# A change to a kernel

A Trainium2 kernel in Tile for eight cores. Each change is traced through the code before it is run; then its result is given, and at the end why.

## The inputs

From the reference program:

~~~python
kernel_name = 'mk_seq_postln_d1_jaxref_r8_2afdf5'
~~~

The reference program's inputs, by name, type and shape, before any split over the cores:

~~~text
L0_attn_mu: bfloat16 [4, 1024, 128]
L0_attn_Wq: bfloat16 [128, 128]
L0_attn_bq: bfloat16 [128]
L0_attn_Wk: bfloat16 [128, 128]
L0_attn_bk: bfloat16 [128]
L0_attn_Wv: bfloat16 [128, 128]
L0_attn_bv: bfloat16 [128]
L0_attn_Wm1: bfloat16 [256, 128]
L0_attn_bm1: bfloat16 [128]
L0_attn_Wm2: bfloat16 [128, 128]
L0_attn_bm2: bfloat16 [128]
L0_attn_Wo: bfloat16 [256, 128]
L0_attn_bo: bfloat16 [128]
L0_ffn_norm_scale: bfloat16 [128]
L0_ffn_w_router: bfloat16 [8, 128]
L0_ffn_w_up: bfloat16 [8, 512, 128]
L0_ffn_w_down: bfloat16 [8, 128, 256]
~~~

## The kernel

This version passes the check below.

~~~python
import numpy as np
import concourse.bass as bass
import concourse.tile as tile
from concourse import mybir
F32 = mybir.dt.float32
BF = mybir.dt.bfloat16
ALU = mybir.AluOpType
AF = mybir.ActivationFunctionType
SCALE = 1.0 / float(np.sqrt(128.0))
NEG = -1.0e30
EIGHT = ("core_a", "core_b", "hbm")
GROUP = [list(range(8))]
def input_shard_spec():
    return {
        "L0_attn_mu": (("core_a", "core_b"), None, None),
        "L0_ffn_w_up": (EIGHT, None, None),
        "L0_ffn_w_down": (EIGHT, None, None),
    }
def kernel(tc, ins, outs):
    nc = tc.nc
    out = outs[0]
    pid = nc.tensor.partition_id()
    h = nc.tensor.snap(pid % 2)
    mu = ins["L0_attn_mu"]
    A = lambda n: ins["L0_attn_" + n]
    Fi = lambda n: ins["L0_ffn_" + n]
    with (
        tc.sbuf_pool(name="const", bufs=1) as cp,
        tc.sbuf_pool(name="work", bufs=2) as wp,
        tc.sbuf_pool(name="work4", bufs=4) as wp4,
        tc.psum_pool(name="ps2", bufs=2) as ps2,
        tc.psum_pool(name="ps1", bufs=1) as ps1,
        tc.manual_schedule(),
    ):
        sp, pe, act, dve, pool = nc.sync, nc.tensor, nc.scalar, nc.vector, nc.gpsimd
        ct = lambda name, shape, dt=BF: cp.tile(shape, dt, name=name)
        rot = [0, 1, 2, 3]
        def mm(name, shape, dt=F32, b=None):
            if b is None:
                b = rot.pop(0)
                rot.append(b)
            return ps1.tile(shape, dt, name=name, tag=f"b{b}")
        def off(w):
            a = {0: 2, 1: 515, 2: 1, 3: 514, 4: 0}[w]
            return a + h * 514 if w % 2 == 0 else a - h * 513
        offs = [pe.snap(off(w)) for w in range(5)]
        offs_hi = [pe.snap(off(w) + 256) for w in range(5)]
        off_hi = offs_hi[0]
        moff = pe.snap(1 - h)
        mu_sb = ct("mu_sb", [128, 4, 2, 128])
        wq, wk, wv, wm2 = (ct(n, [128, 128]) for n in ("wq", "wk", "wv", "wm2"))
        wm1, wo = ct("wm1", [128, 2, 128]), ct("wo", [128, 2, 128])
        wup, wdn = ct("wup", [128, 2, 2, 128]), ct("wdn", [128, 256])
        wr, bo_row = ct("wr", [8, 128]), ct("bo_row", [1, 128])
        col = {n: ct("col_" + n, [128, 1]) for n in ("bq", "bm1", "bm2", "bv", "ns")}
        as_col = lambda v: v[:].rearrange("(p o) -> p o", o=1)
        mu_v = mu[0].rearrange("(B p r) d -> p B r d", p=128, r=2)
        sp.dma_start(out=mu_sb[:, 2:4], in_=mu_v[:, 2:4])
        sp.dma_start(out=wq[:], in_=A("Wq")[:, :])
        sp.dma_start(out=wk[:], in_=A("Wk")[:, :])
        sp.dma_start(out=mu_sb[:, 0:2], in_=mu_v[:, 0:2])
        sp.dma_start(out=wv[:], in_=A("Wv")[:, :])
        sp.dma_start(out=wm2[:], in_=A("Wm2")[:, :])
        sp.dma_start(out=wo[:], in_=A("Wo").rearrange("(t p) d -> p t d", p=128))
        sp.dma_start(out=bo_row[:], in_=A("bo")[:].rearrange("(o d) -> o d", o=1))
        sp.dma_start(out=wup[:], in_=Fi("w_up")[0].rearrange("(g p c) d -> p g c d", g=2, c=2))
        sp.dma_start(out=wdn[:], in_=Fi("w_down")[0])
        sp.dma_start(out=wm1[:], in_=A("Wm1").rearrange("(t p) d -> p t d", p=128))
        sp.dma_start(out=wr[:], in_=Fi("w_router")[:, :])
        junk = ct("junk", [128, 640])
        dve.memset(junk[:], 0.0)
        act.preload_act_table_set("exp_and_others")
        ident = ct("ident", [128, 128])
        pool.memset(ident[:], 0.0)
        pool.affine_select(out=ident[:], in_=ident[:], compare_op=ALU.not_equal, fill=1.0,
                           base=0, pattern=[[-1, 128]], channel_multiplier=1)
        X = ct("X", [128, 2 * 514])
        Xv = X[:].rearrange("d (r c) -> d r c", r=2)
        pool.memset(Xv[:, :, 0:2], 0.0)
        pool.dma_start(out=col["bq"][:], in_=as_col(A("bq")))
        pool.dma_start(out=col["bm2"][:], in_=as_col(A("bm2")))
        pool.dma_start(out=col["bv"][:], in_=as_col(A("bv")))
        f_ns = ct("f_ns", [128, 1], F32)
        mask = ct("mask", [128, 129])
        pool.memset(mask[:], 0.0)
        pool.affine_select(out=mask[:], in_=mask[:], compare_op=ALU.is_ge, fill=NEG,
                           base=0, pattern=[[-1, 129]], channel_multiplier=1)
        pool.dma_start(out=col["ns"][:], in_=as_col(Fi("norm_scale")))
        pool.dma_start(out=col["bm1"][:], in_=as_col(A("bm1")))
        mh = ct("mh", [128, 2, 1], F32)
        pool.memset(mh[:], -0.5)
        vp = ct("vp", [128, 2, 4, 129])
        pool.memset(vp[:, :, :, 128:129], 1.0)
        ones = ct("ones", [1, 128])
        pool.memset(ones[:], 1.0)
        pool.tensor_copy(f_ns[:], col["ns"][:])
        def warm(n, ap, first=0, cols=512):
            for _ in range(n):
                pe.matmul(ap[:, 0:cols], junk[:, bass.ds(first, 128)], junk[:, 0:cols], start=True, stop=True, skip_group_check=True)
        jt = mm("junkp", [128, 512])
        warm(1, jt[:], h)
        warm(1, jt[:])
        def mu_T(half):
            t = mm("tp", [128, 2, 256], BF)
            for r in range(2):
                for B in range(2):
                    pe.transpose(t[:, r, 128 * B : 128 * B + 128], mu_sb[:, 2 * half + B, r], ident[:])
            dve.tensor_copy(Xv[:, :, 2 + 256 * half : 258 + 256 * half], t[:])
        mu_T(1)
        wqkT, M, bqk, q2 = ct("wqkT", [128, 2, 128]), ct("M", [128, 128]), ct("bqk", [128, 1], F32), ct("q2", [128, 512])
        tk = mm("tp", [128, 2, 128], BF)
        pe.transpose(tk[:, 0], wq[:], ident[:])
        pe.transpose(tk[:, 1], wk[:], ident[:])
        act.copy(wqkT[:], tk[:])
        Mp = mm("Mp", [128, 512])
        warm(1, Mp[:], cols=256)
        mu_T(0)
        pe.matmul(Mp[:, 0:128], wqkT[:, 0], wqkT[:, 1], start=True, stop=True)
        pe.matmul(Mp[:, 128:129], wqkT[:, 1], col["bq"][:], start=True, stop=True)
        act.copy(M[:], Mp[:, 0:128])
        dve.tensor_copy(bqk[:], Mp[:, 128:129])
        def qmm(half):
            cs = slice(256 * half, 256 * half + 256)
            qp = mm("qp", [128, 256])
            warm(half, qp[:], cols=256)
            pe.matmul(qp[:], M[:], X[:, bass.ds(off_hi if half else offs[0], 256)], start=True, stop=True)
            if not half:
                act.activation(q2[:, cs], qp[:], AF.Identity, bias=bqk[:])
            else:
                dve.tensor_scalar(q2[:, cs], qp[:], bqk[:], None, ALU.add)
        S, M8, NM, EX, P, PT = {}, {}, {}, {}, {}, {}
        def scores(j):
            K = 128 * (j + 1)
            s = ps2.tile([128, 2, 512], F32, name="s") if j >= 2 else mm("s1", [128, 2, 256], b=2 - j)
            S[j] = s[:, :, 0:K]
            lq = q2[:, 128 * j : 128 * j + 128]
            for r in range(2):
                pe.matmul(s[:, r, 0:K], lq, Xv[:, r, 2 : 2 + K], start=(j >= 2 or r == 0), stop=False, skip_group_check=True)
                m_ap = mask[:, 0:128] if r == 0 else mask[:, bass.ds(moff, 128)]
                pe.matmul(s[:, r, K - 128 : K], ident[:], m_ap, start=False, stop=True, skip_group_check=True)
        def top8(j):
            M8[j] = wp4.tile([128, 8], F32, name="m8")
            dve.max(M8[j][:], S[j])
            NM[j] = wp4.tile([128, 1], F32, name="nm")
            dve.tensor_scalar(NM[j][:], M8[j][:, 0:1], -SCALE, None, ALU.mult)
        def expo(j):
            EX[j] = wp4.tile([128, 2, 512], BF, name="ex")
            act.activation(EX[j][:, :, 0 : 128 * (j + 1)], S[j], AF.Exp, bias=NM[j][:], scale=SCALE)
        def select(j):
            K = 128 * (j + 1)
            P[j] = wp4.tile([128, 2, 512], BF, name="p")
            dve.scalar_tensor_tensor(P[j][:, :, 0:K], S[j], M8[j][:, 7:8], EX[j][:, :, 0:K], ALU.is_ge, ALU.mult)
        def ptrans_tile(js):
            t = ps2.tile([128, 2, 2, 512], BF, name="pt", tag="s")
            for i, j in enumerate(js):
                PT["ps", j] = t[:, i]
        def ptrans_mm(j):
            for r in range(2):
                for B in range(j + 1):
                    pe.transpose(PT["ps", j][:, r, 128 * B : 128 * B + 128], P[j][:, r, 128 * B : 128 * B + 128], ident[:])
        def ptrans_ev(j):
            K = 128 * (j + 1)
            PT[j] = wp4.tile([128, 2, 512], BF, name="pT")
            dve.tensor_copy(PT[j][:, :, 0:K], PT["ps", j][:, :, 0:K])
        z, st, mv = ct("z", [128, 4, 128], F32), ct("st", [128, 4, 6], F32), ct("mv", [128, 4, 2], F32)
        L = ct("L", [128, 4, 128], F32)
        GP = {}
        def pv_mm(j):
            g = GP[j]
            n = 0
            for r in range(2):
                for B in range(j + 1):
                    pe.matmul(g, PT[j][:, r, 128 * B : 128 * B + 128], vp[:, r, B], start=(n == 0), stop=(n == 2 * j + 1))
                    n += 1
        RZ = {}
        def recips(js):
            for j in js:
                RZ[j] = wp4.tile([128, 1], F32, name="rz")
                dve.reciprocal(RZ[j][:], GP[j][:, 128:129])
        def combine_z(j):
            dve.scalar_tensor_tensor(z[:, j], GP[j][:, 0:128], RZ[j][:], L[:, j], ALU.mult, ALU.add)
        def combine_s(js):
            for j in js:
                dve.bn_stats(st[:, j], z[:, j])
            for j in js:
                dve.bn_aggr(mv[:, j], st[:, j])
        R1, R2 = ct("r1", [128, 4, 1], F32), ct("r2", [128, 4, 1], F32)
        xn, xT, wgt = ct("xn", [128, 4, 128]), ct("xT", [128, 512]), ct("wgt", [128, 4, 8])
        wgtf = ct("wgtf", [128, 2, 1], F32)
        eps_rms, eps_ln = ct("eps_rms", [128, 1], F32), ct("eps_ln", [128, 1], F32)
        pool.memset(eps_rms[:], 1e-11)
        pool.memset(eps_ln[:], 1e-5)
        def norm1_r(j0, eng):
            js = slice(j0, j0 + 2)
            if eng is act:
                act.activation(R2[:, js], mv[:, js, 1:2], AF.Ln, bias=eps_rms[:], scale=1.0 + 1e-6)
                act.activation(R2[:, js], R2[:, js], AF.Exp, scale=-0.5)
            else:
                pool.tensor_scalar(R2[:, js], mv[:, js, 1:2], 1.0 + 1e-6, 1e-11, ALU.mult, ALU.add)
                pool.tensor_tensor(R2[:, js], R2[:, js], mh[:], ALU.pow)
        def norm1_x(j0):
            for j in (j0, j0 + 1):
                dve.tensor_scalar(xn[:, j], z[:, j], mv[:, j, 0:1], R2[:, j], ALU.subtract, ALU.mult)
        sil = ct("sil", [128, 4, 512])
        def local_mm(w, j0, pre):
            pe.matmul(pre, wm1[:, 0], X[:, bass.ds(offs[0] if j0 == 0 else off_hi, 256)], start=True, stop=False, skip_group_check=True)
            o_w = offs[w] if j0 == 0 else offs_hi[w]
            pe.matmul(pre, wm1[:, 1], X[:, bass.ds(o_w, 256)], start=False, stop=True, skip_group_check=True)
        def local_act(w, n, j0, pre):
            act.activation(sil[:, w - 1 : w - 1 + n, 128 * j0 : 128 * j0 + 256], pre, AF.Silu, bias=col["bm1"][:])
        wT, w2 = ct("wT", [128, 2, 128]), ct("w2", [128, 2, 128])
        def fuse_T():
            tw = mm("tp", [128, 2, 128], BF)
            pe.transpose(tw[:, 0], wv[:], ident[:])
            pe.transpose(tw[:, 1], wm2[:], ident[:])
            act.copy(wT[:], tw[:])
        def fuse_mm():
            wf = mm("wf", [128, 2, 128])
            pe.matmul(wf[:, 0], wT[:, 0], wo[:, 1], start=True, stop=True)
            pe.matmul(wf[:, 1], wT[:, 1], wo[:, 0], start=True, stop=True)
            act.copy(w2[:, 0], wf[:, 0])
            act.mul(w2[:, 1], wf[:, 1], 0.25)
        brow = ct("brow", [1, 128])
        EV = {}
        def bias_row_mm():
            bp = EV["bp"] = mm("bp", [1, 128])
            pe.matmul(bp[:], col["bm2"][:], wo[:, 0], start=True, stop=False)
            pe.matmul(bp[:], col["bv"][:], wo[:, 1], start=False, stop=False)
            pe.matmul(bp[:], ones[:, 0:1], bo_row[:], start=False, stop=True)
        def bias_row_ev():
            act.copy(brow[:], EV["bp"][:])
        mine = ct("mine", [128, 6, 128])
        dv = wdn[:].rearrange("d (h c) -> d c h", c=2)
        def expert_up():
            tu = mm("tp", [128, 4, 128], BF)
            for i in range(4):
                pe.transpose(tu[:, i], wup[:, i // 2, i % 2], ident[:])
            act.activation(mine[:, 0:4], tu[:], AF.Copy, scale=f_ns[:])
        def expert_dn_T():
            td = EV["td"] = mm("tp", [128, 2, 128], BF)
            for c in range(2):
                pe.transpose(td[:, c], dv[:, c], ident[:])
        def expert_dn_ev():
            act.mul(mine[:, 4:6], EV["td"][:], 0.5)
        def vprime(r):
            pvp = mm("pv", [128, 4, 128], b=1 + r)
            for B in range(4):
                pe.matmul(pvp[:, B], Xv[:, r, 2 + 128 * B : 130 + 128 * B], w2[:, 0], start=(B == 0), stop=False, skip_group_check=True)
            pe.matmul(pvp[:], ones[:], brow[:].unsqueeze(1).to_broadcast([1, 4, 128]), start=False, stop=True, skip_group_check=True)
            act.copy(vp[:, r, :, 0:128], pvp[:])
        fuse_T()
        qmm(1)
        qmm(0)
        fuse_mm()
        expert_up()
        scores(3)
        bias_row_mm()
        bias_row_ev()
        rot[:] = [3, 0, 1, 2]
        expert_dn_T()
        scores(2)
        vprime(0)
        vprime(1)
        preA = [mm("pre", [128, 2, 256], b=3 * (1 - i)) for i in range(2)]
        scores(1)
        scores(0)
        top8(3)
        expo(3)
        expert_dn_ev()
        W = ct("W", [128, 8, 6, 128])
        with tc.collective(replica_groups=GROUP, shared_outs=[W[:]], sems=1) as cc:
            (recv,) = cc.sems
            inc = cc.remote_dma_broadcast_einops(W[:].rearrange("p e c d -> p e (c d)"), mine[:].rearrange("p c d -> p (c d)"),
                                                 remote_sem=recv, repeat="R p f -> S p R f")
            cc.wait_inc(recv, inc, acquire=[W[:]])
        top8(2)
        expo(2)
        top8(1)
        expo(1)
        top8(0)
        expo(0)
        act.preload_act_table_set("silu_and_others")
        warm(3, preA[0][:].rearrange("p w t -> p (w t)"))
        for i in range(2):
            for w in (1, 2):
                local_mm(2 * i + w, 2, preA[i][:, w - 1])
            local_act(2 * i + 1, 2, 2, preA[i][:])
        L_ps = mm("Lp", [128, 4, 128], b=3)
        def L_base(j0):
            pe.matmul(L_ps[:, j0 : j0 + 2], ident[:], mu_sb[:, j0 : j0 + 2, bass.ds(h, 1), :], start=True, stop=False, skip_group_check=True)
        def L_part(w, j0):
            for B in (j0 + 1, j0):
                pe.matmul(L_ps[:, B], sil[:, w, 128 * B : 128 * B + 128], w2[:, 1], start=False, stop=(w == 3), skip_group_check=True)
        def L_evac(j0):
            act.copy(L[:, j0 : j0 + 2], L_ps[:, j0 : j0 + 2])
        select(3)
        ptrans_tile((3, 2))
        ptrans_mm(3)
        select(2)
        ptrans_ev(3)
        ptrans_mm(2)
        ptrans_ev(2)
        select(1)
        select(0)
        L_base(2)
        for w in range(4):
            L_part(w, 2)
        L_evac(2)
        for j in (3, 2):
            GP[j] = mm("g", [128, 129], b=3 - j)[:]
            pv_mm(j)
            recips((j,))
            combine_z(j)
            dve.bn_stats(st[:, j], z[:, j])
        for j in (3, 2):
            dve.bn_aggr(mv[:, j], st[:, j])
        norm1_r(2, pool)
        ptrans_tile((1, 0))
        ptrans_mm(1)
        ptrans_mm(0)
        preB = ps2.tile([128, 2, 512], F32, name="preB", tag="s")
        preBv = preB[:].rearrange("p a (b t) -> p (a b) t", b=2)
        for w in range(1, 5):
            local_mm(w, 0, preBv[:, w - 1])
        local_act(1, 4, 0, preBv)
        ptrans_ev(1)
        ptrans_ev(0)
        norm1_x(2)
        g10 = mm("g", [128, 2, 129], b=2)
        GP[1], GP[0] = g10[:, 0], g10[:, 1]
        pv_mm(1)
        pv_mm(0)
        L_base(0)
        for w in range(4):
            L_part(w, 0)
        twr = mm("tp", [128, 8], BF, b=1)
        pe.transpose(twr[:], wr[:], ident[0:8, 0:8])
        wrT = ct("wrT", [128, 8])
        act.activation(wrT[:], twr[:], AF.Copy, scale=f_ns[:])
        def norm1_b(j0):
            js = slice(j0, j0 + 2)
            pool.tensor_scalar(R1[:, js], mv[:, js, 1:2], 0.25, 2.5e-6, ALU.mult, ALU.add)
            pool.tensor_tensor(R1[:, js], R1[:, js], mh[:], ALU.pow)
        def x_T(j0, eng):
            xt = mm("tp", [128, 256], BF, b=0 if j0 else None)
            for i in range(2):
                pe.transpose(xt[:, 128 * i : 128 * i + 128], xn[:, j0 + i], ident[:])
            (act.copy if eng is act else dve.tensor_copy)(xT[:, 128 * j0 : 128 * j0 + 256], xt[:])
        def route(j0):
            lg = mm("lg", [128, 512], b=1 if j0 else None)[:, 0:16].rearrange("p (j e) -> p j e", j=2)
            for i in range(2):
                j = j0 + i
                pe.matmul(lg[:, i], xT[:, 128 * j : 128 * j + 128], wrT[:], start=True, stop=True)
            l8 = wp.tile([128, 2, 8], F32, name="l8")
            for i in range(2):
                dve.max(l8[:, i], lg[:, i])
            nb = wp.tile([128, 2, 1], F32, name="nb")
            th = wp.tile([128, 2, 8], F32, name="th")
            for i in range(2):
                dve.tensor_scalar(nb[:, i], l8[:, i, 0:1], l8[:, i, 1:2], -0.5, ALU.add, ALU.mult)
                act.activation(th[:, i], lg[:, i], AF.Tanh, bias=nb[:, i])
            mk = wp.tile([128, 2, 8], F32, name="mk")
            dve.tensor_tensor(mk[:], lg[:], l8[:, :, 1:2].to_broadcast([128, 2, 8]), ALU.is_ge)
            def fin():
                if j0 == 2:
                    dve.scalar_tensor_tensor(wgtf[:], th[:, :, 0:1], 1.0, mk[:, :, 0:1], ALU.add, ALU.mult)
                dve.scalar_tensor_tensor(wgt[:, j0 : j0 + 2], th[:], 1.0, mk[:], ALU.add, ALU.mult)
            return fin
        y, SG, XW, HH, DG, XP, GT = {}, {}, {}, {}, {}, {}, {}
        def gates(j0, q, junk_n=0):
            xs = xT[:, 128 * j0 : 128 * j0 + 256]
            gp = GT[j0, q] = ps2.tile([128, 2, 2, 256], F32, name="s")
            warm(junk_n, gp[:, 0].rearrange("p c t -> p (c t)"))
            for i in range(2):
                for c in range(2):
                    pe.matmul(gp[:, i, c], W[:, 2 * q + i, 2 + c], xs, start=True, stop=True)
        def silu(j0, q):
            SG[j0, q] = ct(f"sg{j0}{q}", [128, 2, 2, 256])
            act.activation(SG[j0, q][:], GT[j0, q][:], AF.Silu)
        def diag(j0, q):
            dg = DG[j0, q] = ct(f"dg{j0}{q}", [128, 2, 2, 128])
            for i in range(2):
                if (j0, q, i) == (2, 0, 0):
                    for k in range(2):
                        dve.tensor_scalar(dg[:, i, k], ident[:], wgtf[:, k, 0:1], None, ALU.mult)
                    continue
                wv_ = wgt[:, j0 : j0 + 2, 2 * q + i : 2 * q + i + 1].to_broadcast([128, 2, 128])
                pool.affine_select(out=dg[:, i], in_=wv_, compare_op=ALU.is_equal, fill=0.0,
                                   base=0, pattern=[[0, 2], [-1, 128]], channel_multiplier=1)
        def weigh(j0, q):
            xp = XP[j0, q] = mm("xp", [128, 2, 256])
            for i in range(2):
                for k in range(2):
                    pe.matmul(xp[:, i, 128 * k : 128 * k + 128], xn[:, j0 + k], DG[j0, q][:, i, k], start=True, stop=True)
        def weigh_evac(j0, q, eng):
            XW[j0, q] = wp.tile([128, 2, 256], BF, name="xw")
            (act.copy if eng is act else dve.tensor_copy)(XW[j0, q][:], XP[j0, q][:])
        def ups(j0, q):
            for i in range(2):
                up = mm("up", [128, 2, 256])
                for c in range(2):
                    pe.matmul(up[:, c], W[:, 2 * q + i, c], XW[j0, q][:, i], start=True, stop=True)
                HH[j0, q, i] = wp4.tile([128, 2, 256], BF, name="hh")
                dve.tensor_tensor(HH[j0, q, i][:], up[:], SG[j0, q][:, i], ALU.mult)
        def ups_slot(j0, q, k):
            ts = slice(128 * k, 128 * k + 128)
            up = mm("up", [128, 2, 2, 128])
            for i in range(2):
                for c in range(2):
                    pe.matmul(up[:, i, c], W[:, 2 * q + i, c], XW[j0, q][:, i, ts], start=True, stop=True)
            t = HH["slot", k] = wp4.tile([128, 2, 2, 128], BF, name="hh")
            dve.tensor_tensor(t[:], up[:], SG[j0, q][:, :, :, ts], ALU.mult)
        def downs_slot(j0, q, k):
            for i in range(2):
                for c in range(2):
                    pe.matmul(y[j0][:, k], HH["slot", k][:, i, c], W[:, 2 * q + i, 4 + c],
                              start=False, stop=(i == 1 and c == 1), skip_group_check=True)
        def downs(j0, q):
            if q == 0:
                y[j0] = Y[:, j0 : j0 + 2]
            n = 0
            for k in range(2):
                for i in range(2):
                    for c in range(2):
                        pe.matmul(y[j0][:, k], HH[j0, q, i][:, c, 128 * k : 128 * k + 128], W[:, 2 * q + i, 4 + c],
                                  start=(q == 0 and n == 0), stop=(q == 3 and i == 1 and c == 1), skip_group_check=True)
                        n += 1
        o = ct("o", [128, 4, 128])
        every = {j0: ct(f"every{j0}", [128, 2, 8, 128]) for j0 in (0, 2)}
        out_v = out.rearrange("b (B p r) d -> p B b (r d)", p=128, r=2)
        z2, st2, mv2, r3 = ct("z2", [128, 4, 128], F32), ct("st2", [128, 4, 6], F32), ct("mv2", [128, 4, 2], F32), ct("r3", [128, 4, 1], F32)
        def norm2_z(j):
            dve.scalar_tensor_tensor(z2[:, j], z[:, j], R1[:, j], y[j // 2 * 2][:, j % 2], ALU.mult, ALU.add)
        def norm2_s(j):
            dve.bn_stats(st2[:, j], z2[:, j])
        def norm2_a(j):
            dve.bn_aggr(mv2[:, j], st2[:, j])
        def norm2_o(j):
            dve.tensor_scalar(o[:, j], z2[:, j], mv2[:, j, 0:1], r3[:, j], ALU.subtract, ALU.mult)
        x_T(2, dve)
        L_evac(0)
        finA = route(2)
        gates(2, 0)
        silu(2, 0)
        gates(2, 1)
        recips((1, 0))
        combine_z(1)
        combine_z(0)
        finA()
        rot[:] = [3, 1, 2]
        diag(2, 0)
        combine_s((1, 0))
        diag(2, 1)
        norm1_r(0, pool)
        weigh(2, 0)
        weigh_evac(2, 0, dve)
        silu(2, 1)
        gates(2, 2)
        silu(2, 2)
        norm1_x(0)
        diag(2, 2)
        diag(2, 3)
        Y = mm("y", [128, 4, 128], b=0)
        steps = [(j0, q) for j0 in (2, 0) for q in range(4)]
        with tc.collective(replica_groups=GROUP, shared_outs=[every[2][:], every[0][:]], sems=4) as cc:
            incs = {}
            def send(j):
                incs[j] = cc.remote_dma_broadcast_einops(every[j // 2 * 2][:, j % 2], o[:, j], remote_sem=cc.sems[j], repeat="R p f -> S p R f")
            def take(j):
                e = every[j // 2 * 2][:, j % 2]
                cc.wait_inc(cc.sems[j], incs[j], acquire=[e])
                sp.dma_start(out=out_v[:, j], in_=e.rearrange("p (b r) d -> p b (r d)", r=2))
            for n, (j0, q) in enumerate(steps):
                if n + 1 < len(steps):
                    weigh(*steps[n + 1])
                if n < 7:
                    ups(j0, q)
                else:
                    ups_slot(j0, q, 0)
                    ups_slot(j0, q, 1)
                if n + 1 < len(steps):
                    weigh_evac(*steps[n + 1], dve if n == 0 else act)
                if n + 3 < len(steps):
                    gates(*steps[n + 3])
                    silu(*steps[n + 3])
                if n == 0:
                    x_T(0, act)
                    finB = route(0)
                    finB()
                    for q_ in range(4):
                        diag(0, q_)
                    norm1_b(2)
                    norm1_b(0)
                if n > 0:
                    downs(*steps[n - 1])
                if n == 4:
                    for f in (norm2_z, norm2_s, norm2_a):
                        f(2)
                        f(3)
                    pool.tensor_scalar(r3[:, 2:4], mv2[:, 2:4, 1:2], 1e-5, None, ALU.add)
                    pool.tensor_tensor(r3[:, 2:4], r3[:, 2:4], mh[:], ALU.pow)
                if n == 5:
                    for j in (2, 3):
                        norm2_o(j)
                        send(j)
            act.preload_act_table_set("natural_log_exp_and_others")
            take(2)
            take(3)
            for j in (0, 1):
                downs_slot(0, 3, j)
            for j in (0, 1):
                for f in (norm2_z, norm2_s, norm2_a):
                    f(j)
                act.activation(r3[:, j], mv2[:, j, 1:2], AF.Ln, bias=eps_ln[:])
                act.activation(r3[:, j], r3[:, j], AF.Exp, scale=-0.5)
            for j in (0, 1):
                norm2_o(j)
                send(j)
            take(0)
            take(1)
~~~

## The check

Each version is built for the chip and then run in the instruction-level simulator with its race detector on. The run must end, and the outputs must be finite and agree with the reference within bounds. A version can fail by a data race, a semaphore race, a deadlock, NaN or inf, wrong values, a read of memory that it has not written, or a refusal by the build. The simulator fills memory that was never written with NaN and refuses most reads of bytes that still belong to an earlier tile. Tile gives a tile its slot at its first write; tiles of one tag take their slots in the order in which the code first writes them, while other ready work may be reordered; a deadlock over slots is found when the kernel is built.

## Change 1, to the kernel above

~~~diff
--- before.py
+++ after.py
@@ -131,7 +131,7 @@
         S, M8, NM, EX, P, PT = {}, {}, {}, {}, {}, {}
         def scores(j):
             K = 128 * (j + 1)
-            s = ps2.tile([128, 2, 512], F32, name="s") if j >= 2 else mm("s1", [128, 2, 256], b=2 - j)
+            s = ps2.tile([128, 2, 512], F32, name="s") if j >= 2 else mm("s1", [128, 2, 256], b=0 if j else 2)
             S[j] = s[:, :, 0:K]
             lq = q2[:, 128 * j : 128 * j + 128]
             for r in range(2):
@@ -220,15 +220,14 @@
             pe.matmul(wf[:, 1], wT[:, 1], wo[:, 0], start=True, stop=True)
             act.copy(w2[:, 0], wf[:, 0])
             act.mul(w2[:, 1], wf[:, 1], 0.25)
-        brow = ct("brow", [1, 128])
+        brow = ct("brow", [128, 128])
         EV = {}
-        def bias_row_mm():
-            bp = EV["bp"] = mm("bp", [1, 128])
-            pe.matmul(bp[:], col["bm2"][:], wo[:, 0], start=True, stop=False)
-            pe.matmul(bp[:], col["bv"][:], wo[:, 1], start=False, stop=False)
-            pe.matmul(bp[:], ones[:, 0:1], bo_row[:], start=False, stop=True)
-        def bias_row_ev():
-            act.copy(brow[:], EV["bp"][:])
+        def bias_row():
+            bp = mm("bp", [128, 128], b=0)
+            pe.matmul(bp[:], col["bm2"][:].to_broadcast([128, 128]), wo[:, 0], start=True, stop=False)
+            pe.matmul(bp[:], col["bv"][:].to_broadcast([128, 128]), wo[:, 1], start=False, stop=False)
+            pe.matmul(bp[:], ones[:], bo_row[:], start=False, stop=True)
+            act.copy(brow[:], bp[:])
         mine = ct("mine", [128, 6, 128])
         dv = wdn[:].rearrange("d (h c) -> d c h", c=2)
         def expert_up():
@@ -245,8 +244,7 @@
         def vprime(r):
             pvp = mm("pv", [128, 4, 128], b=1 + r)
             for B in range(4):
-                pe.matmul(pvp[:, B], Xv[:, r, 2 + 128 * B : 130 + 128 * B], w2[:, 0], start=(B == 0), stop=False, skip_group_check=True)
-            pe.matmul(pvp[:], ones[:], brow[:].unsqueeze(1).to_broadcast([1, 4, 128]), start=False, stop=True, skip_group_check=True)
+                pe.matmul(pvp[:, B], Xv[:, r, 2 + 128 * B : 130 + 128 * B], w2[:, 0], start=True, stop=True)
             act.copy(vp[:, r, :, 0:128], pvp[:])
         fuse_T()
         qmm(1)
@@ -254,14 +252,13 @@
         fuse_mm()
         expert_up()
         scores(3)
-        bias_row_mm()
-        bias_row_ev()
         rot[:] = [3, 0, 1, 2]
         expert_dn_T()
-        scores(2)
+        bias_row()
         vprime(0)
         vprime(1)
-        preA = [mm("pre", [128, 2, 256], b=3 * (1 - i)) for i in range(2)]
+        scores(2)
+        preA = [mm("pre", [128, 2, 256], b=(3, 1)[i]) for i in range(2)]
         scores(1)
         scores(0)
         top8(3)
@@ -287,7 +284,9 @@
             local_act(2 * i + 1, 2, 2, preA[i][:])
         L_ps = mm("Lp", [128, 4, 128], b=3)
         def L_base(j0):
-            pe.matmul(L_ps[:, j0 : j0 + 2], ident[:], mu_sb[:, j0 : j0 + 2, bass.ds(h, 1), :], start=True, stop=False, skip_group_check=True)
+            lp = L_ps[:, j0 : j0 + 2]
+            pe.matmul(lp, ident[:], mu_sb[:, j0 : j0 + 2, bass.ds(h, 1), :], start=True, stop=False, skip_group_check=True)
+            pe.matmul(lp, ident[:], brow[:].unsqueeze(1).to_broadcast([128, 2, 128]), start=False, stop=False, skip_group_check=True)
         def L_part(w, j0):
             for B in (j0 + 1, j0):
                 pe.matmul(L_ps[:, B], sil[:, w, 128 * B : 128 * B + 128], w2[:, 1], start=False, stop=(w == 3), skip_group_check=True)
@@ -307,7 +306,7 @@
             L_part(w, 2)
         L_evac(2)
         for j in (3, 2):
-            GP[j] = mm("g", [128, 129], b=3 - j)[:]
+            GP[j] = mm("g", [128, 129], b=j - 2)[:]
             pv_mm(j)
             recips((j,))
             combine_z(j)
@@ -354,13 +353,14 @@
             l8 = wp.tile([128, 2, 8], F32, name="l8")
             for i in range(2):
                 dve.max(l8[:, i], lg[:, i])
-            nb = wp.tile([128, 2, 1], F32, name="nb")
-            th = wp.tile([128, 2, 8], F32, name="th")
-            for i in range(2):
-                dve.tensor_scalar(nb[:, i], l8[:, i, 0:1], l8[:, i, 1:2], -0.5, ALU.add, ALU.mult)
-                act.activation(th[:, i], lg[:, i], AF.Tanh, bias=nb[:, i])
+            ls = wp.tile([128, 2, 1], F32, name="ls")
+            dve.tensor_tensor(ls[:], l8[:, :, 0:1], l8[:, :, 1:2], ALU.add)
+            dl = wp.tile([128, 2, 8], F32, name="dl")
+            dve.scalar_tensor_tensor(dl[:], ls[:].to_broadcast([128, 2, 8]), -0.5, lg[:], ALU.mult, ALU.add)
             mk = wp.tile([128, 2, 8], F32, name="mk")
             dve.tensor_tensor(mk[:], lg[:], l8[:, :, 1:2].to_broadcast([128, 2, 8]), ALU.is_ge)
+            th = wp.tile([128, 2, 8], F32, name="th")
+            act.activation(th[:], dl[:], AF.Tanh)
             def fin():
                 if j0 == 2:
                     dve.scalar_tensor_tensor(wgtf[:], th[:, :, 0:1], 1.0, mk[:, :, 0:1], ALU.add, ALU.mult)
@@ -444,21 +444,20 @@
         silu(2, 0)
         gates(2, 1)
         recips((1, 0))
-        combine_z(1)
-        combine_z(0)
         finA()
         rot[:] = [3, 1, 2]
         diag(2, 0)
-        combine_s((1, 0))
+        combine_z(1)
+        combine_z(0)
         diag(2, 1)
-        norm1_r(0, pool)
         weigh(2, 0)
         weigh_evac(2, 0, dve)
+        combine_s((1, 0))
         silu(2, 1)
         gates(2, 2)
         silu(2, 2)
-        norm1_x(0)
         diag(2, 2)
+        norm1_r(0, pool)
         diag(2, 3)
         Y = mm("y", [128, 4, 128], b=0)
         steps = [(j0, q) for j0 in (2, 0) for q in range(4)]
@@ -479,13 +478,16 @@
                     ups_slot(j0, q, 0)
                     ups_slot(j0, q, 1)
                 if n + 1 < len(steps):
-                    weigh_evac(*steps[n + 1], dve if n == 0 else act)
+                    weigh_evac(*steps[n + 1], act)
+                if n == 0:
+                    norm1_x(0)
+                if n == 1:
+                    x_T(0, act)
+                    finB = route(0)
                 if n + 3 < len(steps):
                     gates(*steps[n + 3])
                     silu(*steps[n + 3])
-                if n == 0:
-                    x_T(0, act)
-                    finB = route(0)
+                if n == 1:
                     finB()
                     for q_ in range(4):
                         diag(0, q_)
~~~

### Trace

1. Hunks in order.
- `scores(1)` moves from PSUM tag b1 to b0; `scores(0)` stays on b2.
- `brow` becomes [128,128]; `bias_row` builds `bp` [128,128] on b0 with broadcast stationary operands.
- `vprime` loses the bias matmul; each block is its own start/stop group.
- Call order changes; `preA` tags become b3, b1 (were b3, b0).
- `L_base` adds an `ident` × `brow` matmul into `L_ps` (b3).
- `GP[3]` goes to b1, `GP[2]` to b0.
- `route` replaces `nb` by `ls`, `dl` and one Tanh.
- `combine_z(1/0)`, `combine_s`, `norm1_r(0)` move later; `norm1_x(0)` enters the loop.
- Loop: `weigh_evac` always on act; `x_T(0)`, `route(0)`, `finB`, `diag(0,*)`, `norm1_b` move to n == 1.

2. Tags before the loop; each of b0..b3 has one slot (`ps1`, bufs=1). The rotation gives junkp b0, tp b1, tk b2, Mp b3, tp b0, tw b1, qp b2, qp b3, wf b0, tu b1. After `rot[:] = [3, 0, 1, 2]`, td takes b3.
- b0: wf, bp, `s1` of j=1, GP[2]. The readers of wf (two act ops in `fuse_mm`) precede `bias_row`; `act.copy(brow[:], bp[:])` precedes `scores(1)`; `select(1)` is written before `pv_mm(2)`.
- b1: tu, pvp(0), preA[1], GP[3], twr. preA[1] is read by `local_act(3, 2, 2, ...)`, well ahead of `pv_mm(3)`. GP[3] is finished by `combine_z(3)` and twr follows.
- b2: pvp(1), S[0], g10. b3: td, preA[0], L_ps, as before.
Each earlier tile's last reader is written before the next tile's first write, so no cycle forms here.

3. Does moving `scores(2)` after `vprime` strain tag "s" (two slots)? Order of first writes is S[3], S[2], pt(3,2), pt(1,0), preB. pt(3,2) needs S[3] freed by `select(3)`, written just before. That order is unchanged.

4. `bias_row` operands. `col["bm2"][:].to_broadcast([128, 128])` is a bf16 SBUF stationary with K=128, M=128 and free step 0. The Trainium skill ("TensorE: Matmul & The Clock Gate") allows column steps from -1,023 to 1,024 for fast weight load, a range that holds 0. `ones` [1,128] against `bo_row` [1,128] gives [128,128]. The first matmul has start=True and the others add. Every partition of `bp` holds bm2·Wo0 + bv·Wo1 + bo. The `col` tiles are filled by the early pool DMAs.

5. Is the bias still added once? Before, it sat in every row of `vp`, and `combine_z` divides by column 128 (the sum of weights), so z received exactly `brow`. Now `ident`ᵀ × broadcast `brow` adds row p of `brow` to partition p of L, for both j. `L_base(2)`: start=True clears the bits of b3 and writes columns 256..511, then the bias matmul adds. `L_base(0)` clears again; the data in 256..511 stays and `L_evac(2)` has been written earlier. The sum is the same.

6. `vprime`: four start=True matmuls in one bank, columns 0..127 up to 384..511, none accumulating. The Trainium skill ("PSUM — Partial Sum Buffer") states that the first flag clears bits and not data, so `act.copy(vp[:, r, :, 0:128], pvp[:])` reads four intact blocks.

7. `route`: `dl = ls * -0.5 + lg`, equal to lg − (l0+l1)/2, the old Tanh argument. `lg` is the single PSUM input, `ls` is an SBUF broadcast. `ls`, `dl`, `th` have two slots each and two uses. `lg` is now read by dve alone, and the values match.

8. Tags from `x_T(2)`. `rot` is [0,1,2,3] after td and every later `mm` up to here names its b. xt takes b0 (after GP[2], freed by `combine_z(2)`), lg b1. `rot[:] = [3, 1, 2]`; `weigh(2, 0)` takes b3, which L_ps left at `L_evac(0)`. g10 (b2) is read last by `combine_z(0)`, written before the loop. Y takes b0. `diag(2,*)` needs `finA()`, which precedes it. `norm1_r(0, pool)` follows `combine_s((1, 0))`, so mv[:, 0:2] is written.

9. Loop by hand, rot = [1,2,3] on entry.
- n=0: XP(2,1) b1; up b2, up b3; evac frees b1; `norm1_x(0)` writes xn[:, 0:2]; gates/silu of steps[3] = (2,3).
- n=1: XP(2,2) b1; ups b2, b3; evac; xt b1 (after that evac, earlier on act); lg b2 (after the hh multiply on dve). `gates(*steps[4])` is (0,0) and reads `xT[:, 0:256]`, written by `x_T(0, act)` just above. `finB`, `diag(0, 0..3)`, `norm1_b`, then `downs(2,0)`.
- n=2: rot = [3,1,2]: XP(2,3) b3; ups b1, b2. lg on b2 was last read by the `mk` op at n=1.
- n=3: `weigh(0, 0)` reads DG[0,0] and xn[:, 0:2], written at n=1 and n=0.
- n=4: `norm2_z(2)` reads R1[:, 2], written at n=1; y[2] is complete after `downs(2,3)`.
- n=7: no weigh; two `ups_slot` tiles rotate on.
All reads find writers.

10. Do the slots of "xw" (2) and "hh" (4) hold? XW(2,0) before the loop, XW(2,1) at n=0, XW(2,2) at n=1 needs XW(2,0) freed by `ups(2,0)` at n=0. HH: two per trip; n=2 needs the pair of n=0, freed by `downs(2,0)` at the end of n=1. Inside n=1, `downs(2,0)` follows `x_T`, `route` and gates on PE; these wait on act's evac and dve's hh multiplies of n=1, which use slots 3 and 4 and need nothing later. The chain resolves.

11. Tag "s" for gates: GT(2,0) follows pt(1,0), GT(2,1) follows preB, and each later GT needs the silu two steps back, written earlier on act. On act at n=1 the order is evac, xT copy, Tanh, silu(0,0); Tanh waits on `dl`, which waits on lg, which waits on the xT copy before it. No backward wait.

12. Bank sharing between engines. g10 holds two groups in b2, each opened with start=True; `pv_mm(1)` ends before `pv_mm(0)` begins, and the skill states that matmuls complete in program order. `combine_z` reads come after both. `diag(2, 0)` on dve now stands before `combine_z(1)` and touches other tiles. Collective semaphores, `send` and `take` are untouched. `brow` occupies the same 256 bytes per partition.

13. Weighing. No slot cycle, unwritten read or changed sum came out of steps 2 to 12. The riskiest new access is the step-0 stationary operand in `bias_row`; the builder's own test for it is not printed, and the step range in step 4 speaks for it. Next is `gates(0,0)` reading xT at n=1, closed by `x_T(0, act)` placed above it. The version is expected to pass.

Verdict before the run: it passes the check (chance of passing: 80 in 100).

### Result

The version passed the check.

## Why change 1 passed

A near version deadlocked:

~~~text
concourse.bass_interp.DeadlockException: Deadlock detected!
Tile bp_276 (needed by I-277, InstMatmult from kernel.py::227) is waiting for a slot of tag 'b0' of pool 'ps1' (bufs=1); all of that tag's slots are held by s1_266.
If the tiles on a line above must be live at the same time, raise bufs= for their tag or give some of them another tag.
Core 0, ins I-278, InstMatmult from kernel.py::228 deadlocked waiting for instruction I-277, InstMatmult from kernel.py::227 to start in instruction I-278
Core 0, ins I-279, InstMatmult from kernel.py::229 deadlocked waiting for instruction I-278, InstMatmult from kernel.py::228 to start in instruction I-279
[cut]
~~~

From that version to this one:

~~~diff
--- before.py
+++ after.py
@@ -224,5 +224,5 @@
         EV = {}
         def bias_row():
-            bp = mm("bp", [128, 128])
+            bp = mm("bp", [128, 128], b=0)
             pe.matmul(bp[:], col["bm2"][:].to_broadcast([128, 128]), wo[:, 0], start=True, stop=False)
             pe.matmul(bp[:], col["bv"][:].to_broadcast([128, 128]), wo[:, 1], start=False, stop=False)
@@ -255,4 +255,5 @@
         rot[:] = [3, 0, 1, 2]
         expert_dn_T()
+        bias_row()
         vprime(0)
         vprime(1)
@@ -261,5 +262,4 @@
         scores(1)
         scores(0)
-        bias_row()
         top8(3)
         expo(3)
~~~

The weak place is tag b0 of `ps1`, which has one slot and now holds both `bp` and the `s1` of `scores(1)`. The call order keeps it right: `bias_row()` stands before `vprime(0)`, so the only reader of `bp`, `act.copy(brow[:], bp[:])`, is written before `scores(1)` first writes `s1`.

The near version called `bias_row()` after `scores(0)`. Its message says that bp_276, needed by matmul I-277, waits for b0, held by s1_266; I-278 and I-279 wait behind it. That `s1` is freed only after `top8(1)`, `expo(1)` and `select(1)`.

The message is cut before the cycle closes. Likely `expo(1)` stands on ScalarE behind the copy out of `bp`, which needs I-277. Likely too, `select(1)` follows `ptrans_ev(3)` on VectorE, whose transposes are behind I-277 on TensorE. The whole body stands under `tc.manual_schedule()`, which makes every engine issue its instructions in the order written, so neither can go ahead.

The rule comes from the message and the code: a tile of a one-slot tag waits until the holder's last reader has run, so that reader must not queue behind the new tile's instructions. A slot deadlock found at build gives no program. The step-0 stationary operand on a chip is not run.

The trace in hindsight. Step 2 decided it: it listed b0 as wf, `bp`, `s1` of j=1, GP[2] and noted that "`act.copy(brow[:], bp[:])` precedes `scores(1)`", the order that the near version broke. The rotations in steps 2, 8 and 9 recount correctly. Step 13 ranked the step-0 stationary operand and the `xT` read as the main risks and left out the b0 order. Steps 4 and 13 rested on a step range that concerns fast weight load rather than legality; the builder's own test is not printed. The result settles that the build and the simulator accept that operand and the four start=True blocks in `vprime`; it settles nothing about the chip.

To carry over. When a change moves a call or retags a tile in a PSUM pool with one slot per tag, list that tag's tiles in order of first write, and check that each holder's last reader is written before the next tile's first write and does not queue behind it on any engine.
